# A change to a kernel

A Trainium2 kernel in raw Bass. Each change is traced through the code before it is run; then its result is given, and at the end why.

## The inputs

The reference program's inputs, by name, type and shape:

~~~text
L0_attn_x: float32 [8, 256, 128]
L0_attn_W_in: float32 [4, 128, 776]
L0_attn_conv_w: float32 [4, 512, 4]
L0_attn_conv_b: float32 [4, 512]
L0_attn_dt_bias: float32 [4, 8]
L0_attn_A_log: float32 [4, 8]
L0_attn_D: float32 [4, 8]
L0_attn_gate_norm_w: float32 [4, 256]
L0_attn_W_out: float32 [4, 256, 128]
L0_attn_block_norm_w: float32 [4, 128]
L0_attn_final_norm_w: float32 [128]
L0_ffn_router_w: float32 [128, 16]
L0_ffn_gate_w: float32 [16, 128, 64]
L0_ffn_up_w: float32 [16, 128, 64]
L0_ffn_down_w: float32 [16, 64, 128]
L0_ffn_shared_gate_w: float32 [128, 128]
L0_ffn_shared_up_w: float32 [128, 128]
L0_ffn_shared_down_w: float32 [128, 128]
L0_c: float32 [8, 128]
L0_wmod: float32 [128, 768]
L1_attn_w_qkv: float32 [128, 384]
L1_attn_b_qkv: float32 [384]
L1_attn_w_proj: float32 [128, 128]
L1_attn_b_proj: float32 [128]
L1_ffn_router_w: float32 [128, 16]
L1_ffn_wg_r: float32 [16, 128, 32]
L1_ffn_wu_r: float32 [16, 128, 32]
L1_ffn_wd_r: float32 [16, 32, 128]
L1_ffn_wg_s: float32 [2, 128, 64]
L1_ffn_wu_s: float32 [2, 128, 64]
L1_ffn_wd_s: float32 [2, 64, 128]
L1_c: float32 [8, 128]
L1_wmod: float32 [128, 768]
~~~

## The kernel

This version passes the check below. Parts that the changes do not touch are left out, as marked.

~~~python
from contextlib import ExitStack
import concourse.bass as bass
from concourse import mybir
P = 128
F32 = mybir.dt.float32
BF16 = mybir.dt.bfloat16
U32 = mybir.dt.uint32
ALU = mybir.AluOpType
ACT = mybir.ActivationFunctionType
AX = mybir.AxisListType
BATCH, SEQ, DM = 8, 256, 128
CHUNK = 128
CHUNKS = BATCH * SEQ // CHUNK
UNIT = 512
UC = UNIT // CHUNK
UNITS = BATCH * SEQ // UNIT
LAYERS = 4
DI, HEADS, HD, NS, TAPS = 256, 8, 32, 128, 4
ZOFF, XOFF, DTOFF, DPROJ = 0, 256, 768, 776
PARTS = 3
PH = PARTS * HEADS
EPS = 1e-5
EXPERTS, AH, AD = 16, 16, 8
PCW, PCB, PGW, PBN, PD_, PDTB, PA_, PLEN = 0, 16, 20, 22, 23, 25, 33, 41
def program(nc, x, W_in, conv_w, conv_b, dt_bias, A_log, D, gate_norm_w, W_out, block_norm_w, final_norm_w,
            c0, wmod0, c1, wmod1, router0, gate0, up0, down0, sgate0, sup0, sdown0, w_qkv, b_qkv, w_proj, b_proj,
            router1, gate1, up1, down1, sgate1, sup1, sdown1, out):
    with ExitStack() as whole:
        sb, sem = allocators(nc, whole)
        bank = [whole.enter_context(nc.psum_tensor(f"bank{i}", [P, 512], F32)) for i in range(8)]
        shared = Shared(sb, sem)
        with ExitStack() as ctx:
            mamba(nc, ctx, bank, shared, x, W_in, conv_w, conv_b, dt_bias, A_log, D, gate_norm_w, W_out,
                  block_norm_w, final_norm_w, c0, wmod0, c1, wmod1,
                  (router0, gate0, up0, down0, sgate0, sup0, sdown0, w_qkv, b_qkv, w_proj, b_proj,
                   router1, gate1, up1, down1, sgate1, sup1, sdown1))
        with ExitStack() as ctx:
            mixture(nc, ctx, bank, shared, shared.moe0, "f0")
        with ExitStack() as ctx:
            attention(nc, ctx, bank, shared)
        with ExitStack() as ctx:
            mixture(nc, ctx, bank, shared, shared.moe1, "f1")
        with ExitStack() as ctx:
            store(nc, ctx, shared, out)
def allocators(nc, ctx):
    def sb(name, shape, dt=F32):
        return ctx.enter_context(nc.sbuf_tensor(name, shape, dt))
    def sem(name):
        return ctx.enter_context(nc.semaphore(name))
    return sb, sem
class Moe:
    def __init__(self, sb, name, f, norm, mod, gate_bc):
        self.f, self.norm, self.mod, self.gate_bc = f, norm, mod, gate_bc
        self.per = P // f
# ... lines 55 to 81 left out
def mamba(nc, ctx, bank, shared, x, W_in, conv_w, conv_b, dt_bias, A_log, D, gate_norm_w, W_out, block_norm_w,
          final_norm_w, c0, wmod0, c1, wmod1, later):
    if True:
# ... lines 85 to 135 left out
        pd_w, pd_r = [sem("pd_w0"), sem("pd_w1")], [sem("pd_r0"), sem("pd_r1")]
        pg_w, pg_r = sem("pg_w"), sem("pg_r")
        pm_w, pm_r = sem("pm_w"), sem("pm_r")
        (s_ld, s_x, s_const, s_setup, s_par, s_mod, s_modps, s_h0, s_ms, s_rs, s_hn, s_acc, s_feat, s_v, s_e,
         s_a, s_cp, s_diff, s_edec, s_dtxd, s_y, s_M, s_g, s_gsq, s_ssq, s_ms2, s_rs2, s_wa, s_wb, s_hend, s_out) = (
            sem(n) for n in ("s_ld s_x s_const s_setup s_par s_mod s_modps s_h0 s_ms s_rs s_hn s_acc s_feat s_v "
                             "s_e s_a s_cp s_diff s_edec s_dtxd s_y s_M s_g s_gsq s_ssq s_ms2 s_rs2 s_wa s_wb s_hend "
                             "s_out").split())
        dchA, dchB, dchS = sem("dchA"), sem("dchB"), sem("dchS")
        BASE = 6
        def at(eng, s, per, n, m):
            eng.wait_ge(s, n * per + m)
        lnv = sb("lnv", [P, CHUNKS])
        bns = sb("bns", [P, CHUNKS, 6])
# ... lines 150 to 152 left out
        def bcsrc(j):
            return (modt[:, 0, :], mod[0][:, 0, :], modt[:, 1, :], mod[0][:, 5, :], mod[1][:, 2, :], mod[1][:, 5, :])[j]
        NPAR = 5 * LAYERS + 2 + HEADS
        LOADS = 4 + 2 * LAYERS + NPAR
        ctx.enter_context(nc.allow_non_contiguous_dma(reason="a few small vectors, laid over partitions"))
        block = ctx.enter_context(nc.Block())
        @block.sync
        def _(sp):
            sp.dma_start(cT[0][:], c0.rearrange("b k -> k b")).then_inc(s_ld, 16)
            sp.dma_start(wmod[0][:], wmod0.rearrange("k (j d) -> k j d", j=6)).then_inc(s_ld, 16)
            sp.dma_start(cT[1][:], c1.rearrange("b k -> k b")).then_inc(s_ld, 16)
            sp.dma_start(wmod[1][:], wmod1.rearrange("k (j d) -> k j d", j=6)).then_inc(s_ld, 16)
            sp.dma_start(x_tok[:], x.rearrange("b (i p) d -> p (b i) d", p=P)).then_inc(s_x, 16)
            for l in range(LAYERS):
                sp.dma_start(wi_all[:, l, :], W_in[l]).then_inc(s_ld, 16)
                sp.dma_start(wo_all[:, l, :, :], W_out[l].rearrange("(q p) d -> p q d", q=2)).then_inc(s_ld, 16)
            for l in range(LAYERS):
                sp.dma_start(par[:, l, PCW:PCW + 16].rearrange("p (g k) -> p g k", g=4),
                            conv_w[l].rearrange("(g p) k -> p g k", p=P)).then_inc(s_ld, 16)
                sp.dma_start(par[:, l, PCB:PCB + 4], conv_b[l].rearrange("(g p) -> p g", p=P),
                            ).then_inc(s_ld, 16)
                sp.dma_start(par[:, l, PGW:PGW + 2], gate_norm_w[l].rearrange("(g p) -> p g", p=P)).then_inc(s_ld, 16)
                sp.dma_start(par[:, l, PBN:PBN + 1], block_norm_w[l:l + 1, :].rearrange("o p -> p o")).then_inc(s_ld, 16)
                sp.dma_start(par[:, l, PDTB:PDTB + 8], dt_bias[l:l + 1, :].partition_broadcast(P)).then_inc(s_ld, 16)
            sp.dma_start(par[:, :, PA_:PA_ + 8], A_log.partition_broadcast(P)).then_inc(s_ld, 16)
            sp.dma_start(fnw[:], final_norm_w.rearrange("(p o) -> p o", o=1)).then_inc(s_ld, 16)
            for h in range(HEADS):
                sp.dma_start(par[32 * (h % 4):32 * (h % 4) + 32, :, PD_ + h // 4],
                            D[:, h].partition_broadcast(32)).then_inc(s_ld, 16)
            (router0, gate0, up0, down0, sgate0, sup0, sdown0, w_qkv, b_qkv, w_proj, b_proj,
             router1, gate1, up1, down1, sgate1, sup1, sdown1) = later
            m0, m1, r0, r1 = shared.moe0, shared.moe1, shared.moe0.routed, shared.moe1.routed
            late = [
                (m0.router[:], router0), (m1.router[:], router1),
                (m0.gate[:, 0:r0, :].rearrange("p g (e f) -> p (g e) f", f=m0.f), gate0.rearrange("e h f -> h e f")),
                (m0.up[:, 0:r0, :].rearrange("p g (e f) -> p (g e) f", f=m0.f), up0.rearrange("e h f -> h e f")),
                (m0.down[:, 0:r0, :], down0.rearrange("(g e) f d -> (e f) g d", g=r0)),
                (m0.gate[:, r0, :], sgate0), (m0.up[:, r0, :], sup0), (m0.down[:, r0, :], sdown0),
                (shared.wqkv[:], w_qkv), (shared.wproj[:], w_proj),
                (shared.bqk[:], b_qkv[0:2 * DM].rearrange("(k p) -> p k", k=2)),
                (shared.bv[:], b_qkv[2 * DM:3 * DM].partition_broadcast(P)),
                (shared.bp[:], b_proj.partition_broadcast(P)),
                (m1.gate[:, 0:r1, :].rearrange("p g (e f) -> p (g e) f", f=m1.f), gate1.rearrange("e h f -> h e f")),
                (m1.up[:, 0:r1, :].rearrange("p g (e f) -> p (g e) f", f=m1.f), up1.rearrange("e h f -> h e f")),
                (m1.down[:, 0:r1, :], down1.rearrange("(g e) f d -> (e f) g d", g=r1)),
                (m1.gate[:, r1, :].rearrange("p (n f) -> p n f", n=2), sgate1.rearrange("n h f -> h n f")),
                (m1.up[:, r1, :].rearrange("p (n f) -> p n f", n=2), sup1.rearrange("n h f -> h n f")),
                (m1.down[:, r1, :], sdown1.rearrange("n f d -> (n f) d")),
            ]
            for dst, src in late:
                sp.dma_start(dst, src).then_inc(shared.s_w2, 16)
            sp.wait_ge(shared.s_w2, 16 * len(late))
        @block.gpsimd
        def _(g):
# ... lines 207 to 245 left out
            def A(m):
                at(g, s_ms, 1, m, 1)
                nc.gpsimd.tensor_tensor(rs[:], ms[:], mhalf[:, 0:UC], ALU.pow).then_inc(s_rs, 1)
            def A2(m, p):
                g.wait_ge(pa_r[0], m * 5 + BASE + 5)
                at(g, s_edec, 1, m, 1)
                src = dtx[p][:].rearrange("p (b i) (h d) -> p b i h d", i=2, h=HEADS)[:, :, 0]
                dst = dtxd[p][:].rearrange("p b (h d) -> p b h d", h=HEADS)
                e = edec[:].rearrange("p (b i) h -> p b i h", i=2)[:, :, 0]
                for b in range(2):
                    ins = nc.gpsimd.tensor_tensor(dst[:, b], src[:, b], e[:, b, :, None].to_broadcast([P, HEADS, HD]),
                                                  ALU.mult)
                ins.then_inc(s_dtxd, 1)
            def B(n):
                at(g, s_ms2, 1, n, 1)
                nc.gpsimd.tensor_tensor(rs2[:], ms2[:], mhalf[:, 0:UC], ALU.pow).then_inc(s_rs2, 1)
            A(0)
            A2(0, 0)
# ... lines 264 to 276 left out
            nc.gpsimd.tensor_tensor(lnv[:], lnv[:], mhalf[:], ALU.pow).then_inc(s_h0, 1)
        @block.tensor
        def _(pe):
            pe.wait_ge(s_mod, 1)
# ... lines 281 to 317 left out
            def xproj(m, g):
                proj(m, 1 + g, XOFF + g * P)
# ... lines 320 to 370 left out
                ins.then_inc(pg_w, 1)
            def Einter(n, p):
                at(pe, pm_r, 3, n, 3)
                at(pe, pd_r[0], 5, n, 0)
                for b in range(2):
                    cs = slice((2 * b + 1) * P, (2 * b + 2) * P)
                    for q in range(2):
                        k = 2 * b + q
                        ins = pe.matmul(PDk[0][:, k * P:(k + 1) * P], selq[:, q, :], cTs[p][:, cs],
                                        start=True, stop=True)
                ins.then_inc(pd_w[0], 1)
            def decay(n, p, i):
                c, q = i // 2, i % 2
                cs = slice(c * P, (c + 1) * P)
                if q == 0:
                    at(pe, pd_r[0], 5, n, 1 + c)
                else:
                    at(pe, pd_r[1], 4, n, c)
                bk = PDk[q]
                pe.matmul(bk[:], identb[:], maskneg[:].rearrange("p h t -> p (h t)"), start=True, stop=False)
                for r in range(4):
# ... lines 392 to 396 left out
            def y(n, p, i):
                c, q = i // 2, i % 2
                at(pe, s_M, 8, n, i + 1)
                if c == 0:
                    at(pe, s_ms2, 1, n, 0)
                for r in range(4):
                    h = 4 * q + r
                    ins = pe.matmul(PY[q][32 * r:32 * r + 32, c * P:(c + 1) * P],
                                    dtx[p][:, c, h * HD:(h + 1) * HD], eb[q][:, r, :], start=True, stop=True)
                ins.then_inc(s_y, 1)
            def outp(n):
                at(pe, s_g, 1, n, 1)
# ... lines 409 to 471 left out
        def _(act):
# ... lines 473 to 516 left out
            def Eint(n):
                at(act, pd_w[0], 5, n, 1)
                nc.scalar.activation(Ei[:].rearrange("p b q t -> p (b q t)"), PDk[0][:], ACT.Exp).then_inc(pd_r[0], 1)
            def Scopy(n):
                at(act, pg_w, 4, n, 2)
                nc.scalar.activation(Ssb[:].rearrange("p b d -> p (b d)"), PG[:], ACT.Identity).then_inc(pg_r, 1)
            def E(n, i):
                c, q = i // 2, i % 2
                if q == 0:
                    at(act, pd_w[0], 5, n, 2 + c)
                else:
                    at(act, pd_w[1], 4, n, 1 + c)
                at(act, s_y, 8, n, max(i - 1, 0))
                nc.scalar.activation(eb[q][:].rearrange("p h t -> p (h t)"), PDk[q][:], ACT.Exp).then_inc(pd_r[q], 1)
            def square(n):
                at(act, s_g, 1, n, 1)
                nc.scalar.activation(gsq[:], yt[:], ACT.Square).then_inc(s_gsq, 1)
# ... lines 534 to 566 left out
        def _(v):
            V = nc.vector
# ... lines 569 to 636 left out
            def dt_bias_add(m):
                at(v, pm_w, 3, m, 1)
                V.tensor_tensor(ch(va[0][:]), ch(PM[:, 0:UC * HEADS]),
                                pla[:, None, PDTB:PDTB + 8].to_broadcast([P, UC, HEADS]), ALU.add).then_inc(pm_r, 1)
                at(v, pm_r, 3, m, 1)
                V.scalar_tensor_tensor(va[1][:], va[0][:], -1.0, va[0][:], ALU.mult, ALU.max).then_inc(s_v, 1)
            def softplus(m):
                e, s, s2, p = va[2][:], va[4][:], va[5][:], va[6][:]
# ... lines 645 to 670 left out
            def cT_copy(m, p):
                at(v, pm_w, 3, m, 3)
                V.tensor_copy(cTs[p][:], PM[0:PH, 0:UNIT // 2].bitcast(BF16)).then_inc(pm_r, 1)
            def taps(m, g):
                b, k = (1 + g) % 2, (1 + g) // 2
# ... lines 676 to 695 left out
            def M(n, p, i):
                c, q = i // 2, i % 2
                if i == 0:
                    at(v, pg_r, 4, n, 1)
                if q == 0:
                    at(v, pd_r[0], 5, n, 2 + c)
                else:
                    at(v, pd_r[1], 4, n, 1 + c)
                V.tensor_tensor(eb[q][:], eb[q][:], Gs[p][:, c, None, :].to_broadcast([P, 4, CHUNK]),
                                ALU.mult).then_inc(s_M, 1)
            def yinter(n):
                cB.start(n)
                at(v, pg_w, 4, n, 3)
                at(v, pd_r[0], 5, n, 1)
                V.tensor_tensor(yi[:].rearrange("p b q t -> p (b q t)"), PG[:], Ei[:].rearrange("p b q t -> p (b q t)"),
                                ALU.mult).then_inc(pg_r, 1)
            def gate(n, p):
                for q in range(2):
                    at(v, s_y, 8, n, 7 + q)
                    cB.link(V.scalar_tensor_tensor(yt[:, q, :], feat[p][q][:], plb[:, PD_ + q:PD_ + q + 1], PY[q][:],
                                                   ALU.mult, ALU.add))
                at(v, pg_r, 4, n, 3)
                odd = yt[:].rearrange("p q (b i t) -> p q b i t", b=2, i=2)[:, :, :, 1, :]
                cB.link(V.tensor_tensor(odd, odd, yi[:].rearrange("p b q t -> p q b t"), ALU.add))
                v.wait_ge(pa_r[0], n * 5 + 4 + BASE)
                V.tensor_tensor(yt[:], yt[:], sz[p][:], ALU.mult).then_inc(s_g, 1)
            def meansq(n):
                at(v, s_ssq, 1, n, 1)
                V.tensor_scalar(ms2[:], PY[0][:, 0:UC], 1.0 / DI, EPS, ALU.mult, ALU.add).then_inc(s_ms2, 1)
            def residual(n, hs):
                at(v, s_rs2, 1, n, 1)
                at(v, pg_w, 4, n, 4)
                for c in range(UC):
                    ins = V.scalar_tensor_tensor(h_tok[:, hs + c, :], PG[:, c * P:(c + 1) * P], rs2[:, c:c + 1],
                                                 h_tok[:, hs + c, :], ALU.mult, ALU.add)
                cB.link(ins)
                v.sem_inc(pg_r, 1)
                cB.end()
            fold_a(0)
# ... lines 735 to 784 left out
class Norm:
    def __init__(self, nc, sb, sem, shared, mod, j, bk, w, r, per, tag):
        self.__dict__.update(nc=nc, shared=shared, mod=mod, j=j, bk=bk, w=w, r=r, per=per)
        self.bns, self.bna = sb(f"{tag}_bns", [P, UC, 6]), sb(f"{tag}_bna", [P, UC, 2])
# ... lines 789 to 792 left out
    def vector(self, v, u, link):
        V, x = self.nc.vector, self.shared.x_tok
        for c in range(UC):
            ins = V.bn_stats(self.bns[:, c, :], x[:, u * UC + c, :])
        link(ins)
        V.tensor_scalar(self.modu[:, 0, :], self.mod[:, self.j + 1, bass.ds(2 * u, 2)], 1.0, None, ALU.add)
        V.tensor_scalar(self.modu[:, 1, :], self.mod[:, self.j, bass.ds(2 * u, 2)], 0.0, None,
                        ALU.add).then_inc(self.s_mod, 1)
        for c in range(UC):
            ins = V.bn_aggr(self.bna[:, c, :], self.bns[:, c, :])
        link(ins)
        V.tensor_scalar(self.var[:], self.bna[:, :, 1], EPS, None, ALU.add).then_inc(self.s_var, 1)
        v.wait_ge(self.s_rstd, u + 1)
        for c in range(UC):
            ins = V.tensor_scalar(self.xn[:, c, :], x[:, u * UC + c, :], self.bna[:, c, 0:1], self.rstd[:, c:c + 1],
                                  ALU.subtract, ALU.mult)
        ins.then_inc(self.s_xn, 1)
# ... lines 810 to 812 left out
                                     ALU.pow).then_inc(self.s_rstd, 1)
    def tensor(self, pe, u):
        pe.wait_ge(self.s_xn, u + 1)
        pe.wait_ge(self.r, u * self.per)
        for c in range(UC):
            ins = pe.transpose(self.bk[:, c * P:(c + 1) * P], self.xn[:, c, :], self.shared.ident[:])
        ins.then_inc(self.w, 1)
    def scalar(self, act, u):
        act.wait_ge(self.s_mod, u + 1)
        act.wait_ge(self.w, u * self.per + 1)
        for b in range(2):
            ins = self.nc.scalar.activation(self.hT[:, b * SEQ:(b + 1) * SEQ], self.bk[:, b * SEQ:(b + 1) * SEQ],
# ... lines 825 to 827 left out
def split3(V, link, parts, src, tmp):
    link(V.tensor_copy(parts[0], src))
    link(V.tensor_tensor(tmp, src, parts[0], ALU.subtract))
    link(V.tensor_copy(parts[1], tmp))
    link(V.tensor_tensor(tmp, tmp, parts[1], ALU.subtract))
    return V.tensor_copy(parts[2], tmp)
def mixture(nc, ctx, bank, shared, mo, tag):
    sb, sem0 = allocators(nc, ctx)
    sem = lambda n: sem0(f"{tag}_{n}")
    PGate, PUp, PCo, PAcc, PM = bank[0:2], bank[2:4], bank[4:6], bank[6], bank[7]
    s_mix, s_down, s_lg, s_ex, s_co, s_chain, s_end = (sem(n) for n in "s_mix s_down s_lg s_ex s_co s_chain s_end".split())
    gate_w, gate_r = [sem("gate_w0"), sem("gate_w1")], [sem("gate_r0"), sem("gate_r1")]
    up_w, up_r = [sem("up_w0"), sem("up_w1")], [sem("up_r0"), sem("up_r1")]
    co_w, co_r = [sem("co_w0"), sem("co_w1")], [sem("co_r0"), sem("co_r1")]
    acc_w, acc_r, pm_w, pm_r = sem("acc_w"), sem("acc_r"), sem("pm_w"), sem("pm_r")
    G, R = mo.groups, mo.routed
    turns = [(G + 1) // 2, G // 2]
    cturns = [(R + 1) // 2, R // 2]
    PMT = 3
    norm = Norm(nc, sb, sem, shared, mo.mod, 3, PM, pm_w, pm_r, PMT, tag)
    hT = norm.hT
    lg = sb(f"{tag}_lg", [P, UC, EXPERTS])
# ... lines 850 to 860 left out
    it = [sb(f"{tag}_it{i}", [P, UNIT]) for i in range(2)]
    res = sb(f"{tag}_res", [P, UC, DM])
    block = ctx.enter_context(nc.Block())
    @block.gpsimd
    def _(g):
        with g.Fori(0, UNITS) as u:
            norm.gpsimd(g, u)
    @block.tensor
    def _(pe):
        def gate_up(u, g):
            b = g % 2
            for bk, w, r, wt_ in ((PGate[b], gate_w[b], gate_r[b], mo.gate), (PUp[b], up_w[b], up_r[b], mo.up)):
                pe.wait_ge(r, u * turns[b] + g // 2)
                pe.matmul(bk[:], wt_[:, g, :], hT[:], start=True, stop=True).then_inc(w, 1)
        def coefficients(u, g):
            b = g % 2
            pe.wait_ge(co_r[b], u * cturns[b] + g // 2)
            pe.matmul(PCo[b][:], mo.sel[:, g, :], coT[:], start=True, stop=True).then_inc(co_w[b], 1)
        def down(u, g):
            pe.wait_ge(s_mix, u * G + g + 1)
            if g == 0:
                pe.wait_ge(acc_r, u)
            for c in range(UC):
                ins = pe.matmul(PAcc[:, c * P:(c + 1) * P], it[g % 2][:, c * P:(c + 1) * P], mo.down[:, g, :],
                                start=(g == 0 and c == 0), stop=(g == G - 1), skip_group_check=True)
            ins.then_inc(s_down, 1)
        with pe.Fori(0, UNITS) as u:
            norm.tensor(pe, u)
            pe.wait_ge(pm_r, u * PMT + 1)
            for c in range(UC):
                ins = pe.matmul(PM[:, c * EXPERTS:(c + 1) * EXPERTS], hT[:, c * P:(c + 1) * P], mo.router[:],
                                start=True, stop=True)
            ins.then_inc(pm_w, 1)
            gate_up(u, 0)
            gate_up(u, 1)
            pe.wait_ge(s_co, u + 2)
            pe.wait_ge(pm_r, u * PMT + 2)
            dst = PM[:, 0:UNIT // 2].bitcast(BF16)
            for c in range(UC):
                ins = pe.transpose(dst[:, c * P:(c + 1) * P], cop[:, c, :],
                                   shared.identb[:])
            ins.then_inc(pm_w, 1)
            pe.wait_ge(pm_r, u * PMT + 3)
            for g in range(G):
                if g < R:
                    coefficients(u, g)
                if g >= 1:
                    down(u, g - 1)
                if g >= 1 and g + 1 < G:
                    gate_up(u, g + 1)
            down(u, G - 1)
    @block.scalar
    def _(act):
        with act.Fori(0, UNITS) as u:
            norm.scalar(act, u)
            act.wait_ge(s_lg, u + 1)
            nc.scalar.activation(ex[:], ex[:], ACT.Exp).then_inc(s_ex, 1)
            for g in range(G):
                b = g % 2
                act.wait_ge(gate_w[b], u * turns[b] + g // 2 + 1)
                act.wait_ge(up_r[b], u * turns[b] + g // 2)
                nc.scalar.activation(sg[b][:], PGate[b][:], ACT.Silu).then_inc(gate_r[b], 1)
    @block.vector
    def _(v):
        V = nc.vector
        V.memset(cop[:], 0.0).then_inc(s_co, 1)
        v.wait_ge(s_co, 1)
        ch = Chain(v, s_chain, LN_LINKS + 16 + (4 if mo.norm else 0) + R + 1)
        link = ch.link
        v.wait_ge(shared.s_w2, 16 * 19)
        with v.Fori(0, UNITS) as u:
            ch.start(u)
            norm.vector(v, u, link)
            v.wait_ge(pm_w, u * PMT + 2)
            link(V.tensor_copy(lg[:].rearrange("p c e -> p (c e)"), PM[:, 0:UC * EXPERTS]))
            v.sem_inc(pm_r, 1)
            for c in range(UC):
                ins = V.max(top[:, c, :], lg[:, c, :])
            link(ins)
            V.tensor_tensor(ex[:, :, EXPERTS], top[:, :, 1], top[:, :, 0], ALU.subtract)
            for c in range(UC):
                ins = V.max_index(idx[:, c, :], top[:, c, :], lg[:, c, :])
            link(ins)
            V.tensor_tensor(ex[:, :, 0:EXPERTS], lg[:], top[:, :, 0:1].to_broadcast([P, UC, EXPERTS]),
                            ALU.subtract).then_inc(s_lg, 1)
            link(V.tensor_copy(idf[:], idx[:]))
            for k in range(2):
                link(V.tensor_tensor(oh[k][:], shared.iota[:, None, :].to_broadcast([P, UC, EXPERTS]),
                                     idf[:, :, k:k + 1].to_broadcast([P, UC, EXPERTS]), ALU.is_equal))
            v.wait_ge(s_ex, u + 1)
            link(V.tensor_reduce(z[:], ex[:, :, 0:EXPERTS], AX.X, ALU.add))
            link(V.reciprocal(wt[0][:], z[:]))
            link(V.tensor_tensor(wt[1][:], wt[0][:], ex[:, :, EXPERTS], ALU.mult))
            if mo.norm:
                link(V.scalar_tensor_tensor(z2[:], wt[0][:], 1e-9, wt[1][:], ALU.add, ALU.add))
                link(V.reciprocal(z3[:], z2[:]))
                for k in range(2):
                    link(V.tensor_tensor(wt[k][:], wt[k][:], z3[:], ALU.mult))
            for k in range(2):
                link(V.tensor_tensor(oh[k][:], oh[k][:], wt[k][:, :, None].to_broadcast([P, UC, EXPERTS]), ALU.mult))
            link(V.tensor_tensor(oh[0][:], oh[0][:], oh[1][:], ALU.add))
            split3(V, link, copk, oh[0][:], oh[1][:]).then_inc(s_co, 1)
            v.wait_ge(pm_w, u * PMT + 3)
            V.tensor_copy(coT[:], PM[0:PARTS * EXPERTS, 0:UNIT // 2].bitcast(BF16)).then_inc(pm_r, 1)
            for g in range(G):
                b = g % 2
                v.wait_ge(up_w[b], u * turns[b] + g // 2 + 1)
                v.wait_ge(gate_r[b], u * turns[b] + g // 2 + 1)
                v.wait_ge(s_down, u * G + max(g - 1, 0))
                if g < R:
                    V.tensor_tensor(it[b][:], sg[b][:], PUp[b][:], ALU.mult).then_inc(up_r[b], 1)
                    v.wait_ge(up_r[b], u * turns[b] + g // 2 + 1)
                    v.wait_ge(co_w[b], u * cturns[b] + g // 2 + 1)
                    link(V.tensor_tensor(it[b][:], it[b][:], PCo[b][:], ALU.mult))
                    v.sem_inc(co_r[b], 1)
                    v.sem_inc(s_mix, 1)
                else:
                    V.tensor_tensor(it[b][:], sg[b][:], PUp[b][:], ALU.mult).then_inc(up_r[b], 1)
                    v.wait_ge(up_r[b], u * turns[b] + g // 2 + 1)
                    v.sem_inc(s_mix, 1)
            residual(v, V, link, u, shared, mo.gate_bc, res, PAcc, s_down, (u + 1) * G, acc_r, u + 1)
            ch.end()
def residual(v, V, link, u, shared, gate_bc, res, bk, s_done, value, r, r_value, bias=None):
    v.wait_ge(s_done, value)
    acc = bk[:].rearrange("p (c d) -> p c d", d=DM)
    if bias is not None:
        link(V.tensor_tensor(res[:], acc, bias[:, None, :].to_broadcast([P, UC, DM]), ALU.add))
        acc = res[:]
    for b in range(2):
        ins = V.tensor_tensor(res[:, 2 * b:2 * b + 2, :], acc[:, 2 * b:2 * b + 2, :],
                              gate_bc[:, 2 * u + b, None, :].to_broadcast([P, 2, DM]), ALU.mult)
    ins.then_inc(r, 1)
    v.wait_ge(r, r_value)
    x = shared.x_tok[:, bass.ds(u * UC, UC), :]
    link(V.tensor_tensor(x, x, res[:], ALU.add))
def attention(nc, ctx, bank, shared):
    sb, sem = allocators(nc, ctx)
    PS, PT, PO, PX, PZ = bank[0:2], bank[2:4], bank[4:6], bank[6], bank[7]
    ps_w, ps_r = [sem("ps_w0"), sem("ps_w1")], [sem("ps_r0"), sem("ps_r1")]
    pt_w, pt_r = [sem("pt_w0"), sem("pt_w1")], [sem("pt_r0"), sem("pt_r1")]
    px_w, px_r, pz_w, pz_r, po_r = sem("px_w"), sem("px_r"), sem("pz_w"), sem("pz_r"), sem("po_r")
    s_qm, s_v, s_mp, s_pv, s_on, s_chain = (sem(f"at_{n}") for n in "qm v mp pv on chain".split())
    XT = 8
    SCALE = float(AD) ** -0.5
    GH = 4
    norm = Norm(nc, sb, sem, shared, shared.mod[1], 0, PX, px_w, px_r, XT, "at")
    hT = norm.hT
    qT, kT = sb("qT", [P, UNIT]), sb("kT", [P, UNIT])
    qm = [sb(f"qm{r}", [P, UNIT]) for r in range(GH)]
    bq = sb("bq", [P, 1])
    Vp = sb("Vp", [P, UC, AH, 32])
    mx = sb("mx", [P, UC, AH])
    mt = sb("mt", [P, UC, AH])
    mp = sb("mp", [P, UC, P], BF16)
    mT = [sb(f"mT{i}", [PARTS * AH, SEQ], BF16) for i in range(2)]
    Pt = [sb(f"Pt{i}", [P, 2, SEQ]) for i in range(8)]
    OT = sb("OT", [P, 4, SEQ])
    rec = sb("rec", [P, AH])
    on = sb("on", [P, UC, DM])
    oT = sb("oT", [P, UNIT])
    res = sb("at_res", [P, UC, DM])
    block = ctx.enter_context(nc.Block())
    @block.gpsimd
    def _(g):
        with g.Fori(0, UNITS) as u:
            norm.gpsimd(g, u)
    @block.tensor
    def _(pe):
        def scores(u, b, h):
            i = b * AH + h
            g, r, bk = h // GH, h % GH, i % 2
            pe.wait_ge(ps_r[bk], u * AH + i // 2)
            for c in range(2):
                at0 = b * SEQ + c * P
                ins = pe.matmul(PS[bk][:, c * SEQ:(c + 1) * SEQ], qm[r][32 * g:32 * g + 32, at0:at0 + P],
                                kT[32 * g:32 * g + 32, b * SEQ:(b + 1) * SEQ], start=True, stop=True)
            ins.then_inc(ps_w[bk], 1)
        def maxima(u, b):
            pe.wait_ge(s_mp, u * 2 + b + 1)
            pe.wait_ge(px_r, u * XT + 4 + b)
            dst = PX[:, 0:P].bitcast(BF16)
            for c in range(2):
                ins = pe.transpose(dst[:, c * P:(c + 1) * P], mp[:, 2 * b + c, :],
                                   shared.identb[:])
            ins.then_inc(px_w, 1)
        def scores_T(u, b, h):
            i = b * AH + h
            g, r, bk = h // GH, h % GH, i % 2
            pe.wait_ge(pt_r[bk], u * AH + i // 2)
            for c in range(2):
                at0, half = b * SEQ + c * P, slice(c * SEQ, (c + 1) * SEQ)
                pe.matmul(PT[bk][:, half], shared.selm[:, h, :], mT[b][:], start=True, stop=False)
                ins = pe.matmul(PT[bk][:, half], kT[32 * g:32 * g + 32, at0:at0 + P],
                                qm[r][32 * g:32 * g + 32, b * SEQ:(b + 1) * SEQ], start=False, stop=True)
            ins.then_inc(pt_w[bk], 1)
        def values(u, b, g):
            i = b * AH + GH * g
            for bk in range(2):
                pe.wait_ge(pt_r[bk], u * AH + i // 2 + 2)
            if g % 2 == 0:
                pe.wait_ge(po_r, (u * 2 + b) * 2)
            for c in range(2):
                for r in range(GH):
                    ins = pe.matmul(PO[g // 2][32 * r:32 * r + 32, (g % 2) * SEQ:(g % 2 + 1) * SEQ],
                                    Vp[:, 2 * b + c, GH * g + r, :], Pt[(i + r) % 8][:, c, :],
                                    start=(c == 0), stop=(c == 1))
            ins.then_inc(s_pv, 1)
        def turn_o(u, b):
            pe.wait_ge(po_r, (u * 2 + b + 1) * 2)
            for c in range(2):
                pe.wait_ge(pz_r, u * 4 + 2 * b + c)
                for g in range(4):
                    ins = pe.transpose(PZ[:, g * P:(g + 1) * P], OT[:, g, c * P:(c + 1) * P], shared.ident[:])
                ins.then_inc(pz_w, 1)
        with pe.Fori(0, UNITS) as u:
            norm.tensor(pe, u)
            for k in range(2):
                pe.wait_ge(px_r, u * XT + 1 + k)
                pe.matmul(PX[:], shared.wqkv[:, k * DM:(k + 1) * DM], hT[:], start=True, stop=True).then_inc(px_w, 1)
            pe.wait_ge(px_r, u * XT + 3)
            for c in range(UC):
                ins = pe.matmul(PX[:, c * DM:(c + 1) * DM], hT[:, c * P:(c + 1) * P], shared.wqkv[:, 2 * DM:3 * DM],
                                start=True, stop=True)
            ins.then_inc(px_w, 1)
            pe.wait_ge(s_qm, u + 1)
            for h in range(AH):
                scores(u, 0, h)
            maxima(u, 0)
            pe.wait_ge(px_r, u * XT + 5)
            for h in range(AH):
                scores_T(u, 0, h)
                scores(u, 1, h)
                if h % GH == 1 and h > GH:
                    values(u, 0, h // GH - 1)
            values(u, 0, 3)
            maxima(u, 1)
            pe.wait_ge(px_r, u * XT + 6)
            for h in range(AH):
                scores_T(u, 1, h)
                if h % GH == 1 and h > GH:
                    values(u, 1, h // GH - 1)
                if h == 2:
                    turn_o(u, 0)
            values(u, 1, 3)
            turn_o(u, 1)
            pe.wait_ge(s_on, u * 4 + 4)
            pe.wait_ge(px_r, u * XT + 6)
            for c in range(UC):
                ins = pe.transpose(PX[:, c * P:(c + 1) * P], on[:, c, :], shared.ident[:])
            ins.then_inc(px_w, 1)
            pe.wait_ge(px_r, u * XT + 7)
            for c in range(UC):
                ins = pe.matmul(PX[:, c * DM:(c + 1) * DM], oT[:, c * P:(c + 1) * P], shared.wproj[:],
                                start=True, stop=True)
            ins.then_inc(px_w, 1)
    @block.scalar
    def _(act):
        with act.Fori(0, UNITS) as u:
            norm.scalar(act, u)
            for k, dst, bias, scale in ((0, qT, bq[:, 0:1], SCALE), (1, kT, shared.bqk[:, 1:2], 1.0)):
                act.wait_ge(px_w, u * XT + 2 + k)
                nc.scalar.activation(dst[:], PX[:], ACT.Identity, bias=bias, scale=scale).then_inc(px_r, 1)
            for b in range(2):
                for h in range(AH):
                    i = b * AH + h
                    act.wait_ge(pt_w[i % 2], u * AH + i // 2 + 1)
                    act.wait_ge(s_pv, u * 8 + max(i // GH - 1, 0))
                    nc.scalar.activation(Pt[i % 8][:].rearrange("p c t -> p (c t)"), PT[i % 2][:],
                                         ACT.Exp).then_inc(pt_r[i % 2], 1)
                act.wait_ge(s_pv, u * 8 + b * 4 + 4)
                if b == 1:
                    act.wait_ge(pz_w, u * 4 + 2)
                for k in range(2):
                    nc.scalar.activation(OT[:, 2 * k:2 * k + 2, :].rearrange("p g t -> p (g t)"), PO[k][:],
                                         ACT.Identity).then_inc(po_r, 1)
            act.wait_ge(px_w, u * XT + 7)
            nc.scalar.activation(oT[:], PX[:], ACT.Identity).then_inc(px_r, 1)
    @block.vector
    def _(v):
        V = nc.vector
        ch = Chain(v, s_chain, LN_LINKS + 2 * 5 + 4 + 2)
        link = ch.link
        V.memset(mp[:], 0.0)
        V.memset(Vp[:], 0.0).then_inc(s_v, 1)
        v.wait_ge(s_v, 1)
        V.memset(Vp[:, :, :, AD], 1.0)
        V.tensor_scalar(bq[:], shared.bqk[:, 0:1], SCALE, None, ALU.mult).then_inc(s_v, 1)
        v.wait_ge(s_v, 2)
        with v.Fori(0, UNITS) as u:
            ch.start(u)
            norm.vector(v, u, link)
            v.wait_ge(px_r, u * XT + 2)
            for r in range(GH):
                ins = V.tensor_scalar(qm[r][:], qT[:], shared.headmask[:, r:r + 1], None, ALU.mult)
            ins.then_inc(s_qm, 1)
            v.wait_ge(px_w, u * XT + 4)
            for c in range(UC):
                ins = V.tensor_tensor(Vp[:, c, :, 0:AD], PX[:, c * DM:(c + 1) * DM].rearrange("p (h d) -> p h d", d=AD),
                                      shared.bv[:].rearrange("p (h d) -> p h d", d=AD), ALU.add)
            ins.then_inc(px_r, 1)
            for b in range(2):
                for h in range(AH):
                    i = b * AH + h
                    v.wait_ge(ps_w[i % 2], u * AH + i // 2 + 1)
                    V.tensor_reduce(mx[:, 2 * b:2 * b + 2, h], PS[i % 2][:].rearrange("p (c t) -> p c t", c=2), AX.X,
                                    ALU.max).then_inc(ps_r[i % 2], 1)
                v.wait_ge(ps_r[1], u * AH + (b + 1) * AH // 2)
                two = slice(2 * b, 2 * b + 2)
                link(V.tensor_scalar(mx[:, two, :], mx[:, two, :], -1.0, None, ALU.mult))
                split3(V, link, [mp[:, two, k * AH:(k + 1) * AH] for k in range(PARTS)], mx[:, two, :],
                       mt[:, two, :]).then_inc(s_mp, 1)
                v.wait_ge(px_w, u * XT + 5 + b)
                V.tensor_copy(mT[b][:], PX[0:PARTS * AH, 0:P].bitcast(BF16)).then_inc(px_r, 1)
            for k in range(4):
                o = PZ[:].rearrange("p (h d) -> p h d", d=32)
                v.wait_ge(pz_w, u * 4 + k + 1)
                link(V.reciprocal(rec[:], o[:, :, AD]))
                V.tensor_tensor(on[:, k, :].rearrange("p (h d) -> p h d", d=AD), o[:, :, 0:AD],
                                rec[:, :, None].to_broadcast([P, AH, AD]), ALU.mult).then_inc(pz_r, 1)
                v.wait_ge(pz_r, u * 4 + k + 1)
                v.sem_inc(s_on, 1)
            residual(v, V, link, u, shared, shared.bc[4], res, PX, px_w, (u + 1) * XT, px_r, (u + 1) * XT,
                     bias=shared.bp)
            ch.end()
def store(nc, ctx, shared, out):
    s_out = ctx.enter_context(nc.semaphore("s_store"))
    block = ctx.enter_context(nc.Block())
    @block.sync
    def _(sp):
        sp.dma_start(out.rearrange("b (i p) d -> p (b i) d", p=P), shared.x_tok[:]).then_inc(s_out, 16)
        sp.wait_ge(s_out, 16)
LN_LINKS = 2
def first(m):
    return isinstance(m, int) and m == 0
KA, KB = 1 + 14 + 5 + 8, 4
class Chain:
    def __init__(self, eng, sem, per):
        self.eng, self.sem, self.per = eng, sem, per
    def start(self, n):
        self.n, self.k = n, 0
    def link(self, ins):
        self.k += 1
        ins.then_inc(self.sem, 1)
        self.eng.wait_ge(self.sem, self.n * self.per + self.k)
    def end(self):
        assert self.k == self.per, self.k
_INS = {"x": "L0_attn_x", "W_in": "L0_attn_W_in", "conv_w": "L0_attn_conv_w", "conv_b": "L0_attn_conv_b",
# ... lines 1208 to 1216 left out
def kernel(**inputs):
# ... lines 1218 to 1222 left out
    for arg, name in _INS.items():
        a = np.ascontiguousarray(inputs[name])
        arrays[f"in_{arg}"] = a
        args[arg] = nc.dram_tensor(f"in_{arg}", a.shape, mybir.dt.from_np(a.dtype), kind="ExternalInput").ap()
    args["out"] = nc.dram_tensor("out_x", (BATCH, SEQ, DM), F32, kind="ExternalOutput").ap()
# ... lines 1228 to 1231 left out
~~~

## The check

Each version is built for the chip and then run in the instruction-level simulator with its race detector on. The run must end, and the outputs must be finite and agree with the reference within bounds. A version can fail by a data race, a semaphore race, a deadlock, NaN or inf, wrong values, a read of memory that it has not written, or a refusal by the build. The simulator fills memory that was never written with NaN and refuses most reads of bytes that still belong to an earlier tile. The race detector takes semaphore waits and drains, with what follows from them, as order. Queue order serves between TensorE's matmuls and transposes, except in the row-tile case below; on another engine it does not order a compute instruction's write after an earlier compute instruction's read, whatever the distance. It also counts as data races, when nothing orders them, two engines on one PSUM bank and 32-partition quadrant, reads included; two matmuls from different row tiles of one tiling mode into one bank and quadrant; and two Pool instructions in which different Q7 cores both read or both write the same 16 partitions, the cores being counted from each operand's start partition. A wait on an engine's compute instruction covers its earlier compute instructions. Most reads of SBUF or PSUM bytes last written under another tensor's name are refused, padding included.

## Change 1, to the kernel above

~~~diff
--- before.py
+++ after.py
@@ -20,6 +20,7 @@
 PARTS = 3
 PH = PARTS * HEADS
 EPS = 1e-5
+FREE = 1
 EXPERTS, AH, AD = 16, 16, 8
 PCW, PCB, PGW, PBN, PD_, PDTB, PA_, PLEN = 0, 16, 20, 22, 23, 25, 33, 41
 def program(nc, x, W_in, conv_w, conv_b, dt_bias, A_log, D, gate_norm_w, W_out, block_norm_w, final_norm_w,
@@ -158,6 +159,8 @@
         block = ctx.enter_context(nc.Block())
         @block.sync
         def _(sp):
+            for free in (*pd_r, s_ms2, s_y):
+                sp.sem_inc(free, FREE)
             sp.dma_start(cT[0][:], c0.rearrange("b k -> k b")).then_inc(s_ld, 16)
             sp.dma_start(wmod[0][:], wmod0.rearrange("k (j d) -> k j d", j=6)).then_inc(s_ld, 16)
             sp.dma_start(cT[1][:], c1.rearrange("b k -> k b")).then_inc(s_ld, 16)
@@ -257,7 +260,7 @@
                                                   ALU.mult)
                 ins.then_inc(s_dtxd, 1)
             def B(n):
-                at(g, s_ms2, 1, n, 1)
+                at(g, s_ms2, 1, n, 1 + FREE)
                 nc.gpsimd.tensor_tensor(rs2[:], ms2[:], mhalf[:, 0:UC], ALU.pow).then_inc(s_rs2, 1)
             A(0)
             A2(0, 0)
@@ -371,7 +374,7 @@
                 ins.then_inc(pg_w, 1)
             def Einter(n, p):
                 at(pe, pm_r, 3, n, 3)
-                at(pe, pd_r[0], 5, n, 0)
+                at(pe, pd_r[0], 5, n, 0 + FREE)
                 for b in range(2):
                     cs = slice((2 * b + 1) * P, (2 * b + 2) * P)
                     for q in range(2):
@@ -383,9 +386,9 @@
                 c, q = i // 2, i % 2
                 cs = slice(c * P, (c + 1) * P)
                 if q == 0:
-                    at(pe, pd_r[0], 5, n, 1 + c)
+                    at(pe, pd_r[0], 5, n, 1 + c + FREE)
                 else:
-                    at(pe, pd_r[1], 4, n, c)
+                    at(pe, pd_r[1], 4, n, c + FREE)
                 bk = PDk[q]
                 pe.matmul(bk[:], identb[:], maskneg[:].rearrange("p h t -> p (h t)"), start=True, stop=False)
                 for r in range(4):
@@ -398,7 +401,7 @@
                 c, q = i // 2, i % 2
                 at(pe, s_M, 8, n, i + 1)
                 if c == 0:
-                    at(pe, s_ms2, 1, n, 0)
+                    at(pe, s_ms2, 1, n, 0 + FREE)
                 for r in range(4):
                     h = 4 * q + r
                     ins = pe.matmul(PY[q][32 * r:32 * r + 32, c * P:(c + 1) * P],
@@ -526,7 +529,7 @@
                     at(act, pd_w[0], 5, n, 2 + c)
                 else:
                     at(act, pd_w[1], 4, n, 1 + c)
-                at(act, s_y, 8, n, max(i - 1, 0))
+                at(act, s_y, 8, n, max(i - 1, 0) + FREE)
                 nc.scalar.activation(eb[q][:].rearrange("p h t -> p (h t)"), PDk[q][:], ACT.Exp).then_inc(pd_r[q], 1)
             def square(n):
                 at(act, s_g, 1, n, 1)
@@ -698,20 +701,20 @@
                 if i == 0:
                     at(v, pg_r, 4, n, 1)
                 if q == 0:
-                    at(v, pd_r[0], 5, n, 2 + c)
+                    at(v, pd_r[0], 5, n, 2 + c + FREE)
                 else:
-                    at(v, pd_r[1], 4, n, 1 + c)
+                    at(v, pd_r[1], 4, n, 1 + c + FREE)
                 V.tensor_tensor(eb[q][:], eb[q][:], Gs[p][:, c, None, :].to_broadcast([P, 4, CHUNK]),
                                 ALU.mult).then_inc(s_M, 1)
             def yinter(n):
                 cB.start(n)
                 at(v, pg_w, 4, n, 3)
-                at(v, pd_r[0], 5, n, 1)
+                at(v, pd_r[0], 5, n, 1 + FREE)
                 V.tensor_tensor(yi[:].rearrange("p b q t -> p (b q t)"), PG[:], Ei[:].rearrange("p b q t -> p (b q t)"),
                                 ALU.mult).then_inc(pg_r, 1)
             def gate(n, p):
                 for q in range(2):
-                    at(v, s_y, 8, n, 7 + q)
+                    at(v, s_y, 8, n, 7 + q + FREE)
                     cB.link(V.scalar_tensor_tensor(yt[:, q, :], feat[p][q][:], plb[:, PD_ + q:PD_ + q + 1], PY[q][:],
                                                    ALU.mult, ALU.add))
                 at(v, pg_r, 4, n, 3)
@@ -813,7 +816,7 @@
                                      ALU.pow).then_inc(self.s_rstd, 1)
     def tensor(self, pe, u):
         pe.wait_ge(self.s_xn, u + 1)
-        pe.wait_ge(self.r, u * self.per)
+        pe.wait_ge(self.r, u * self.per + FREE)
         for c in range(UC):
             ins = pe.transpose(self.bk[:, c * P:(c + 1) * P], self.xn[:, c, :], self.shared.ident[:])
         ins.then_inc(self.w, 1)
@@ -861,6 +864,10 @@
     it = [sb(f"{tag}_it{i}", [P, UNIT]) for i in range(2)]
     res = sb(f"{tag}_res", [P, UC, DM])
     block = ctx.enter_context(nc.Block())
+    @block.sync
+    def _(sp):
+        for free in (*gate_r, *up_r, *co_r, acc_r, pm_r, s_down):
+            sp.sem_inc(free, FREE)
     @block.gpsimd
     def _(g):
         with g.Fori(0, UNITS) as u:
@@ -870,23 +877,23 @@
         def gate_up(u, g):
             b = g % 2
             for bk, w, r, wt_ in ((PGate[b], gate_w[b], gate_r[b], mo.gate), (PUp[b], up_w[b], up_r[b], mo.up)):
-                pe.wait_ge(r, u * turns[b] + g // 2)
+                pe.wait_ge(r, u * turns[b] + g // 2 + FREE)
                 pe.matmul(bk[:], wt_[:, g, :], hT[:], start=True, stop=True).then_inc(w, 1)
         def coefficients(u, g):
             b = g % 2
-            pe.wait_ge(co_r[b], u * cturns[b] + g // 2)
+            pe.wait_ge(co_r[b], u * cturns[b] + g // 2 + FREE)
             pe.matmul(PCo[b][:], mo.sel[:, g, :], coT[:], start=True, stop=True).then_inc(co_w[b], 1)
         def down(u, g):
             pe.wait_ge(s_mix, u * G + g + 1)
             if g == 0:
-                pe.wait_ge(acc_r, u)
+                pe.wait_ge(acc_r, u + FREE)
             for c in range(UC):
                 ins = pe.matmul(PAcc[:, c * P:(c + 1) * P], it[g % 2][:, c * P:(c + 1) * P], mo.down[:, g, :],
                                 start=(g == 0 and c == 0), stop=(g == G - 1), skip_group_check=True)
             ins.then_inc(s_down, 1)
         with pe.Fori(0, UNITS) as u:
             norm.tensor(pe, u)
-            pe.wait_ge(pm_r, u * PMT + 1)
+            pe.wait_ge(pm_r, u * PMT + 1 + FREE)
             for c in range(UC):
                 ins = pe.matmul(PM[:, c * EXPERTS:(c + 1) * EXPERTS], hT[:, c * P:(c + 1) * P], mo.router[:],
                                 start=True, stop=True)
@@ -894,13 +901,13 @@
             gate_up(u, 0)
             gate_up(u, 1)
             pe.wait_ge(s_co, u + 2)
-            pe.wait_ge(pm_r, u * PMT + 2)
+            pe.wait_ge(pm_r, u * PMT + 2 + FREE)
             dst = PM[:, 0:UNIT // 2].bitcast(BF16)
             for c in range(UC):
                 ins = pe.transpose(dst[:, c * P:(c + 1) * P], cop[:, c, :],
                                    shared.identb[:])
             ins.then_inc(pm_w, 1)
-            pe.wait_ge(pm_r, u * PMT + 3)
+            pe.wait_ge(pm_r, u * PMT + 3 + FREE)
             for g in range(G):
                 if g < R:
                     coefficients(u, g)
@@ -918,7 +925,7 @@
             for g in range(G):
                 b = g % 2
                 act.wait_ge(gate_w[b], u * turns[b] + g // 2 + 1)
-                act.wait_ge(up_r[b], u * turns[b] + g // 2)
+                act.wait_ge(up_r[b], u * turns[b] + g // 2 + FREE)
                 nc.scalar.activation(sg[b][:], PGate[b][:], ACT.Silu).then_inc(gate_r[b], 1)
     @block.vector
     def _(v):
@@ -965,23 +972,23 @@
             for g in range(G):
                 b = g % 2
                 v.wait_ge(up_w[b], u * turns[b] + g // 2 + 1)
-                v.wait_ge(gate_r[b], u * turns[b] + g // 2 + 1)
-                v.wait_ge(s_down, u * G + max(g - 1, 0))
+                v.wait_ge(gate_r[b], u * turns[b] + g // 2 + 1 + FREE)
+                v.wait_ge(s_down, u * G + max(g - 1, 0) + FREE)
                 if g < R:
                     V.tensor_tensor(it[b][:], sg[b][:], PUp[b][:], ALU.mult).then_inc(up_r[b], 1)
-                    v.wait_ge(up_r[b], u * turns[b] + g // 2 + 1)
+                    v.wait_ge(up_r[b], u * turns[b] + g // 2 + 1 + FREE)
                     v.wait_ge(co_w[b], u * cturns[b] + g // 2 + 1)
                     link(V.tensor_tensor(it[b][:], it[b][:], PCo[b][:], ALU.mult))
                     v.sem_inc(co_r[b], 1)
                     v.sem_inc(s_mix, 1)
                 else:
                     V.tensor_tensor(it[b][:], sg[b][:], PUp[b][:], ALU.mult).then_inc(up_r[b], 1)
-                    v.wait_ge(up_r[b], u * turns[b] + g // 2 + 1)
+                    v.wait_ge(up_r[b], u * turns[b] + g // 2 + 1 + FREE)
                     v.sem_inc(s_mix, 1)
             residual(v, V, link, u, shared, mo.gate_bc, res, PAcc, s_down, (u + 1) * G, acc_r, u + 1)
             ch.end()
 def residual(v, V, link, u, shared, gate_bc, res, bk, s_done, value, r, r_value, bias=None):
-    v.wait_ge(s_done, value)
+    v.wait_ge(s_done, value + FREE)
     acc = bk[:].rearrange("p (c d) -> p c d", d=DM)
     if bias is not None:
         link(V.tensor_tensor(res[:], acc, bias[:, None, :].to_broadcast([P, UC, DM]), ALU.add))
@@ -990,7 +997,7 @@
         ins = V.tensor_tensor(res[:, 2 * b:2 * b + 2, :], acc[:, 2 * b:2 * b + 2, :],
                               gate_bc[:, 2 * u + b, None, :].to_broadcast([P, 2, DM]), ALU.mult)
     ins.then_inc(r, 1)
-    v.wait_ge(r, r_value)
+    v.wait_ge(r, r_value + FREE)
     x = shared.x_tok[:, bass.ds(u * UC, UC), :]
     link(V.tensor_tensor(x, x, res[:], ALU.add))
 def attention(nc, ctx, bank, shared):
@@ -1020,6 +1027,10 @@
     oT = sb("oT", [P, UNIT])
     res = sb("at_res", [P, UC, DM])
     block = ctx.enter_context(nc.Block())
+    @block.sync
+    def _(sp):
+        for free in (*ps_r, *pt_r, po_r, px_r, pz_r, s_pv):
+            sp.sem_inc(free, FREE)
     @block.gpsimd
     def _(g):
         with g.Fori(0, UNITS) as u:
@@ -1029,7 +1040,7 @@
         def scores(u, b, h):
             i = b * AH + h
             g, r, bk = h // GH, h % GH, i % 2
-            pe.wait_ge(ps_r[bk], u * AH + i // 2)
+            pe.wait_ge(ps_r[bk], u * AH + i // 2 + FREE)
             for c in range(2):
                 at0 = b * SEQ + c * P
                 ins = pe.matmul(PS[bk][:, c * SEQ:(c + 1) * SEQ], qm[r][32 * g:32 * g + 32, at0:at0 + P],
@@ -1037,7 +1048,7 @@
             ins.then_inc(ps_w[bk], 1)
         def maxima(u, b):
             pe.wait_ge(s_mp, u * 2 + b + 1)
-            pe.wait_ge(px_r, u * XT + 4 + b)
+            pe.wait_ge(px_r, u * XT + 4 + b + FREE)
             dst = PX[:, 0:P].bitcast(BF16)
             for c in range(2):
                 ins = pe.transpose(dst[:, c * P:(c + 1) * P], mp[:, 2 * b + c, :],
@@ -1046,7 +1057,7 @@
         def scores_T(u, b, h):
             i = b * AH + h
             g, r, bk = h // GH, h % GH, i % 2
-            pe.wait_ge(pt_r[bk], u * AH + i // 2)
+            pe.wait_ge(pt_r[bk], u * AH + i // 2 + FREE)
             for c in range(2):
                 at0, half = b * SEQ + c * P, slice(c * SEQ, (c + 1) * SEQ)
                 pe.matmul(PT[bk][:, half], shared.selm[:, h, :], mT[b][:], start=True, stop=False)
@@ -1056,9 +1067,9 @@
         def values(u, b, g):
             i = b * AH + GH * g
             for bk in range(2):
-                pe.wait_ge(pt_r[bk], u * AH + i // 2 + 2)
+                pe.wait_ge(pt_r[bk], u * AH + i // 2 + 2 + FREE)
             if g % 2 == 0:
-                pe.wait_ge(po_r, (u * 2 + b) * 2)
+                pe.wait_ge(po_r, (u * 2 + b) * 2 + FREE)
             for c in range(2):
                 for r in range(GH):
                     ins = pe.matmul(PO[g // 2][32 * r:32 * r + 32, (g % 2) * SEQ:(g % 2 + 1) * SEQ],
@@ -1066,18 +1077,18 @@
                                     start=(c == 0), stop=(c == 1))
             ins.then_inc(s_pv, 1)
         def turn_o(u, b):
-            pe.wait_ge(po_r, (u * 2 + b + 1) * 2)
+            pe.wait_ge(po_r, (u * 2 + b + 1) * 2 + FREE)
             for c in range(2):
-                pe.wait_ge(pz_r, u * 4 + 2 * b + c)
+                pe.wait_ge(pz_r, u * 4 + 2 * b + c + FREE)
                 for g in range(4):
                     ins = pe.transpose(PZ[:, g * P:(g + 1) * P], OT[:, g, c * P:(c + 1) * P], shared.ident[:])
                 ins.then_inc(pz_w, 1)
         with pe.Fori(0, UNITS) as u:
             norm.tensor(pe, u)
             for k in range(2):
-                pe.wait_ge(px_r, u * XT + 1 + k)
+                pe.wait_ge(px_r, u * XT + 1 + k + FREE)
                 pe.matmul(PX[:], shared.wqkv[:, k * DM:(k + 1) * DM], hT[:], start=True, stop=True).then_inc(px_w, 1)
-            pe.wait_ge(px_r, u * XT + 3)
+            pe.wait_ge(px_r, u * XT + 3 + FREE)
             for c in range(UC):
                 ins = pe.matmul(PX[:, c * DM:(c + 1) * DM], hT[:, c * P:(c + 1) * P], shared.wqkv[:, 2 * DM:3 * DM],
                                 start=True, stop=True)
@@ -1086,7 +1097,7 @@
             for h in range(AH):
                 scores(u, 0, h)
             maxima(u, 0)
-            pe.wait_ge(px_r, u * XT + 5)
+            pe.wait_ge(px_r, u * XT + 5 + FREE)
             for h in range(AH):
                 scores_T(u, 0, h)
                 scores(u, 1, h)
@@ -1094,7 +1105,7 @@
                     values(u, 0, h // GH - 1)
             values(u, 0, 3)
             maxima(u, 1)
-            pe.wait_ge(px_r, u * XT + 6)
+            pe.wait_ge(px_r, u * XT + 6 + FREE)
             for h in range(AH):
                 scores_T(u, 1, h)
                 if h % GH == 1 and h > GH:
@@ -1104,11 +1115,11 @@
             values(u, 1, 3)
             turn_o(u, 1)
             pe.wait_ge(s_on, u * 4 + 4)
-            pe.wait_ge(px_r, u * XT + 6)
+            pe.wait_ge(px_r, u * XT + 6 + FREE)
             for c in range(UC):
                 ins = pe.transpose(PX[:, c * P:(c + 1) * P], on[:, c, :], shared.ident[:])
             ins.then_inc(px_w, 1)
-            pe.wait_ge(px_r, u * XT + 7)
+            pe.wait_ge(px_r, u * XT + 7 + FREE)
             for c in range(UC):
                 ins = pe.matmul(PX[:, c * DM:(c + 1) * DM], oT[:, c * P:(c + 1) * P], shared.wproj[:],
                                 start=True, stop=True)
@@ -1124,10 +1135,10 @@
                 for h in range(AH):
                     i = b * AH + h
                     act.wait_ge(pt_w[i % 2], u * AH + i // 2 + 1)
-                    act.wait_ge(s_pv, u * 8 + max(i // GH - 1, 0))
+                    act.wait_ge(s_pv, u * 8 + max(i // GH - 1, 0) + FREE)
                     nc.scalar.activation(Pt[i % 8][:].rearrange("p c t -> p (c t)"), PT[i % 2][:],
                                          ACT.Exp).then_inc(pt_r[i % 2], 1)
-                act.wait_ge(s_pv, u * 8 + b * 4 + 4)
+                act.wait_ge(s_pv, u * 8 + b * 4 + 4 + FREE)
                 if b == 1:
                     act.wait_ge(pz_w, u * 4 + 2)
                 for k in range(2):
@@ -1149,7 +1160,7 @@
         with v.Fori(0, UNITS) as u:
             ch.start(u)
             norm.vector(v, u, link)
-            v.wait_ge(px_r, u * XT + 2)
+            v.wait_ge(px_r, u * XT + 2 + FREE)
             for r in range(GH):
                 ins = V.tensor_scalar(qm[r][:], qT[:], shared.headmask[:, r:r + 1], None, ALU.mult)
             ins.then_inc(s_qm, 1)
@@ -1164,7 +1175,7 @@
                     v.wait_ge(ps_w[i % 2], u * AH + i // 2 + 1)
                     V.tensor_reduce(mx[:, 2 * b:2 * b + 2, h], PS[i % 2][:].rearrange("p (c t) -> p c t", c=2), AX.X,
                                     ALU.max).then_inc(ps_r[i % 2], 1)
-                v.wait_ge(ps_r[1], u * AH + (b + 1) * AH // 2)
+                v.wait_ge(ps_r[1], u * AH + (b + 1) * AH // 2 + FREE)
                 two = slice(2 * b, 2 * b + 2)
                 link(V.tensor_scalar(mx[:, two, :], mx[:, two, :], -1.0, None, ALU.mult))
                 split3(V, link, [mp[:, two, k * AH:(k + 1) * AH] for k in range(PARTS)], mx[:, two, :],
@@ -1177,7 +1188,7 @@
                 link(V.reciprocal(rec[:], o[:, :, AD]))
                 V.tensor_tensor(on[:, k, :].rearrange("p (h d) -> p h d", d=AD), o[:, :, 0:AD],
                                 rec[:, :, None].to_broadcast([P, AH, AD]), ALU.mult).then_inc(pz_r, 1)
-                v.wait_ge(pz_r, u * 4 + k + 1)
+                v.wait_ge(pz_r, u * 4 + k + 1 + FREE)
                 v.sem_inc(s_on, 1)
             residual(v, V, link, u, shared, shared.bc[4], res, PX, px_w, (u + 1) * XT, px_r, (u + 1) * XT,
                      bias=shared.bp)
~~~

### Trace

1. The diff, in order.
   - `FREE = 1` is a new constant.
   - mamba sync: `sem_inc` by 1 on `pd_r[0]`, `pd_r[1]`, `s_ms2`, `s_y`, ahead of the DMAs.
   - mamba waits: `B`, `Einter`, `decay`, `y`, `E`, `M`, `yinter` and `gate` raise their waits on those four by 1.
   - `Norm.tensor`: the wait on `self.r` rises by 1.
   - mixture: a new sync body credits `gate_r`, `up_r`, `co_r`, `acc_r`, `pm_r`, `s_down`; PE, ACT and DVE waits on them rise by 1.
   - `residual`: `v.wait_ge(s_done, value + FREE)` and `v.wait_ge(r, r_value + FREE)`.
   - attention: a new sync body credits `ps_r`, `pt_r`, `po_r`, `px_r`, `pz_r`, `s_pv`; waits on them rise by 1.
   No buffer, bank, shape or operand changes.

2. mamba, `pd_r[0]`. Increments per unit are `Eint` 1 and `E` for i = 0, 2, 4, 6, so 5, matching `at(..., 5, n, ...)`. With the credit, n=0: `Einter` waits 1, `decay` c=0 waits 2, c=1 waits 3, c=3 waits 5; `M` c=0 waits 3, c=3 waits 6. At n=1 `Einter` waits 6 = 5+1. Could ACT's increment meet the wait for 1 instead of sync's? `Eint` first waits `at(act, pd_w[0], 5, n, 1)`, a count reached only with `Einter`'s increment, after its own wait. Sync's increment therefore precedes every ACT increment. The line that closes it is `at(act, pd_w[0], 5, n, 1)`.

3. `pd_r[1]`: increments are 4 per unit. n=0: `decay` waits 1, 2, 3, 4 and `M` waits 2, 3, 4, 5. ACT's increment for q=1 needs `pd_w[1]`, which follows PE's wait for 1. No substitute increment exists.

4. `s_y`: 8 per unit. `E(0, 0)` waits 1, `E(0, 1)` waits 1, `E(0, 2)` waits 2, `E(0, 7)` waits 7. Could `y` give the first 1? `y(0, ·, 0)` waits `s_M` at 1, which needs `M`, which needs `pd_r[0]` at 3 and so `E(0, 0)` itself. No. `gate` waits 8 and 9, that is 7 or 8 real increments plus the credit, already ordered through ACT's wait. `s_ms2`: `y` with c=0 waits n+1, `B` waits n+2; `meansq` adds 1 per unit and follows the `y` matmuls through `s_ssq`. The printed lines agree. Parts of `cum`, `decay`, `outp`, `sumsq` and others are left out, so any wait there on these four cannot be checked.

5. Norm: `pe.wait_ge(self.r, u * self.per + FREE)`. The `r` passed is `pm_r` in mixture and `px_r` in attention. Both tuples include it: `(*gate_r, *up_r, *co_r, acc_r, pm_r, s_down)` and `(..., px_r, ...)`. At u=0 the wait is for 1, given by sync; ACT's first increment of it comes after `self.w`, after this wait.

6. mixture PM: `PMT = 3`. The router matmul waits 2, the coefficient transpose 3, the later wait 4 (u=0); at u=1 they are 5, 6, 7. Increments are ACT's evacuation of the norm bank, the `lg` copy and the `coT` copy. The real counts needed are 1, 2, 3 as before. The shift is exact.

7. mixture gate/up banks. PE `gate_up(0, 0)` waits 1 on `gate_r[0]` and on `up_r[0]`. ACT g=0 waits `up_r[0]` at 1: could DVE have met it? DVE's increment waits `gate_r[0]` at 2, needing ACT's own Silu. No. ACT g=2 waits 2: credit plus DVE's product for g=0, so `sg[0]` is free. DVE waits `gate_r` at 2, then `up_r` at 2 after its own product. For the last g the value is `u * turns[b] + g // 2 + 1 + FREE`, one above the real count. Closed by `v.wait_ge(gate_r[b], u * turns[b] + g // 2 + 1 + FREE)`.

8. `s_down`: DVE waits 1, 1, 2, 3 for g = 0, 1, 2, 3 at u=0. `down(0, 0)` needs `s_mix` at 1, after DVE's g=0 wait, so sync's credit is the only source of the first 1. g=2 reuses `it[0]` after `down(0, 0)`, count 2. Sound. `co_r` and `acc_r`: PE waits 1 first, DVE increments afterwards, and `residual` waits `acc_r` at u+2 with the credit present.

9. `residual` as called by mixture: `s_done` is `s_down`, value `(u + 1) * G`, now plus 1. `s_down` holds the credit plus G per unit, so u=0 reaches G+1 exactly and u=3 reaches 4G+1. It returns.

10. attention, credited semaphores. `ps_r`: PE waits 1 for i=0 and 1, 2 for i=2; DVE after b=0 waits `ps_r[1]` at 9, with 8 real reductions plus 1. `pt_r`: `values(0, 0, 0)` waits 3, two exps per bank plus 1. `po_r`: waits 1, then `turn_o` waits 3. `pz_r`: 1, 2, 3, 4 in PE, 2 to 5 in DVE. `s_pv`: ACT waits 1 at first; `values` needs `pt_r` from ACT, so it cannot substitute. At the end of b=0 the wait is 5 = four `values` plus 1. All balance.

11. attention `px_r`, XT = 8. Real increments: norm evacuation 1, q 2, k 3, `Vp` 4, `mT` 5 and 6, `oT` 7, `residual` 8. PE waits with the credit 1, 2, 3, 4, 5, 6, 6, 7, 7, 8; DVE waits 3 for `qT`. Each is the real count plus 1. Closed.

12. attention `px_w`: the call is `residual(v, V, link, u, shared, shared.bc[4], res, PX, px_w, (u + 1) * XT, px_r, (u + 1) * XT, bias=shared.bp)`. Here `s_done` is `px_w`, a producer semaphore. Does it receive a credit? The sync body is `for free in (*ps_r, *pt_r, po_r, px_r, pz_r, s_pv):`, without `px_w`. PE's increments in unit 0: norm transpose 1, q 2, k 3, V 4, `maxima` 5 and 6, transpose of `on` 7, projection 8. `px_w` ends at 8. `v.wait_ge(s_done, value + FREE)` asks for 9. ACT's waits on `px_w` (`u * XT + 2 + k`, `u * XT + 7`) and DVE's (`u * XT + 4`, `u * XT + 5 + b`) were left unshifted, which agrees with no credit.

13. Can the ninth increment come from unit 1? PE enters u=1 and runs `norm.tensor`: `pe.wait_ge(self.s_xn, u + 1)` asks for 2. `s_xn` is raised only by DVE in `norm.vector`, once per unit, and DVE's unit 1 begins after `residual` of unit 0. DVE waits for PE's `px_w`, PE waits for DVE's `s_xn`. ACT at u=1 waits `s_mod` at 2, also DVE's. Pool's norm power waits on DVE's variance signal as far as the names show; its head is left out, but it raises `s_rstd`, not `px_w`. Nobody can advance.

14. Rest: the second mixture and `store` are never reached. The new sync bodies use distinct semaphores with no SBUF or PSUM access, and the printed waits on the credited semaphores rise by the same 1, so they add no data race. Every credit is consumed by an engine before any other increment of that semaphore, as steps 2 to 11 show, so no semaphore race was found ahead of this point.

15. Weighing: the shared helper `residual` adds FREE to `s_done`. That fits `s_down`, which is credited, and not `px_w`, which is not. The stop is certain on every schedule, at attention's first unit, after mamba and the first mixture, whose printed waits balance. Forecast: a hang, with DVE waiting for `px_w` at 9 while it stays at 8.

Verdict before the run: it deadlocks (chance of passing: 2 in 100).

### Result

The version deadlocked.

~~~text
DeadlockException: Deadlock detected!
simulate(): machine quiescent with 7 timeline(s) still parked — deadlock:
  Core 0: DVE waits for PE, PE waits for DVE.
  The program has branches, so an instruction said to be still to come may never run.
  Core 0: DVE is stuck at I-6231 (TensorTensor, kernel.py:994): px_w (Sem182) is 8 and must be >= 9. PE I-5285 (Matmult, kernel.py:821) adds 1 on each pass of its loop, and PE is stuck in that loop at I-6864; 7 more instructions would add to it.
  Core 0: PE is stuck at I-6864 (FusedRegOps, just before kernel.py:821): at_xn (Sem195) is 1 and must be >= 2. DVE I-6021 (TensorScalarPtr, kernel.py:810) adds 1 on each pass of its loop, and DVE is stuck in that loop at I-6231.
  Core 0: ACT is stuck at I-6872 (FusedRegOps, just before kernel.py:827): at_mod (Sem196) is 1 and must be >= 2. DVE I-6002 (TensorScalarPtr, kernel.py:802) adds 1 on each pass of its loop, and DVE is stuck in that loop at I-6231.
  Core 0: SP is stuck at I-6270 (EventSemaphore): barrier_Pool_Activation_PE_DVE_SP_release (Sem97) is 0 and must be >= 1. PL I-6273 (EventSemaphore) would add 4, but comes 6 instructions after I-5264, where PL is stuck; 2 more instructions would add to it.
  Core 0: PL is stuck at I-5264 (TensorTensor, kernel.py:815): at_var (Sem193) is 1 and must be >= 2. DVE I-6014 (TensorScalarPtr, kernel.py:807) adds 1 on each pass of its loop, and DVE is stuck in that loop at I-6231.
~~~

## Trying a fix

Step 12 already found this fault, and step 15 placed it in `residual`. DVE stuck at I-6231, with `px_w` at 8 against 9, is that `s_done` wait; `at_xn` at 1 against 2 is step 13's PE wait. The credit belongs in the mixture's argument, since only `s_down` holds one.

~~~diff
--- before.py
+++ after.py
@@ -986,8 +986,8 @@
                     v.wait_ge(up_r[b], u * turns[b] + g // 2 + 1 + FREE)
                     v.sem_inc(s_mix, 1)
-            residual(v, V, link, u, shared, mo.gate_bc, res, PAcc, s_down, (u + 1) * G, acc_r, u + 1)
+            residual(v, V, link, u, shared, mo.gate_bc, res, PAcc, s_down, (u + 1) * G + FREE, acc_r, u + 1)
             ch.end()
 def residual(v, V, link, u, shared, gate_bc, res, bk, s_done, value, r, r_value, bias=None):
-    v.wait_ge(s_done, value + FREE)
+    v.wait_ge(s_done, value)
     acc = bk[:].rearrange("p (c d) -> p c d", d=DM)
     if bias is not None:
~~~

Attention's `residual` now waits for `px_w` at 8 in the first unit, which the projection supplies; the mixture still waits for `s_down` at G+1. The wait on `r` keeps its credit, because `acc_r` and `px_r` are both credited. The risk is a fault in attention's later units, the second mixture or the store, none of which the failed run reached. The printed counts there balance, and no uncounted increment was found free to race, so a pass is likely. Chance of passing: 93 in 100.

The patched version passed the check.

The run confirms that both callers of `residual` end their waits and that the outputs agree; nothing was run on a chip. The patch cures the fault and gives up no part of the change; its two edited lines were only tested together. One phrase of the forecast is false: "none of which the failed run reached". PE, ACT and Pool had already entered attention's second unit; only DVE was still in the first.

## Why change 1 failed

The deciding rule comes from the code: a wait may include the credit only if its semaphore received one. Before the change neither `s_down` nor `px_w` held a credit, so `v.wait_ge(s_done, value)` asked each caller's semaphore for exactly what PE adds to it. A chip would be harmed too (not run): the Trainium skill's page on debugging hangs lists an unsatisfiable set of semaphore waits as a cause of kernel hangs.

The trace in hindsight. The trace's forecast was right. Steps 12 and 13 decided it, and both hold. Step 4 left waits in the omitted parts of `cum`, `decay`, `outp` and `sumsq` unchecked, and step 13 spoke of Pool "as far as the names show". The failing run reached attention, which settles that mamba and the first mixture do not hang. The message puts Pool at `at_var`, as step 13 supposed. The waits of the second mixture and the claim of no races in step 14 fit the patched version, which keeps all those credits and passed.

To carry over. When initial credits are added to some semaphores and their waits are shifted, check every shifted wait in a shared helper against each caller's argument. A wait on a semaphore that got no credit must keep its old value.
